# A change to a kernel

A Trainium2 kernel in raw Bass. Each change is traced through the code before it is run; then its result is given, and at the end why.

## The inputs

From the reference program:

~~~python
kernel_name = 'mk_adj_ffn_d1_adj_r2_6eced2'
~~~

The reference program's inputs, by name, type and shape:

~~~text
x: float32 [2048, 512]
adj: float32 [2048, 2048]
L0_ffn_shared_w1: float32 [1024, 512]
L0_ffn_shared_w2: float32 [512, 1024]
L0_ffn_expert_w1: float32 [8, 1024, 512]
L0_ffn_expert_w2: float32 [8, 512, 1024]
L0_ffn_router_w: float32 [8, 512]
L0_ffn_ln_gamma: float32 [512]
L0_ffn_ln_beta: float32 [512]
~~~

## The kernel

This version passes the check below. Parts that the changes do not touch are left out, as marked.

~~~python
from contextlib import ExitStack
import concourse.bass as bass
from concourse import mybir
ALU = mybir.AluOpType
ACT = mybir.ActivationFunctionType
F32 = mybir.dt.float32
F16 = mybir.dt.float16
BF16 = mybir.dt.bfloat16
I32 = mybir.dt.int32
AX_X = mybir.AxisListType.X
ds = bass.ds
P = 128
N = 2048
D = 512
F = 1024
E = 8
UNITS = E + 1
NT = N // P
DB = D // P
# ... lines 20 to 37 left out
CH = CHUNKS // MACROS
KINDS = CH + 1
# ... lines 40 to 45 stand in the diff
        def sb(name, shape, dt):
            return ctx.enter_context(nc.sbuf_tensor(name, shape, dt))
        def sem(name):
            return ctx.enter_context(nc.semaphore(name))
        x1_dram = nc.dram_tensor("x1_scratch", [N, D], F32, kind="Internal").ap()
# ... lines 51 to 57 stand in the diff
        o = 0
        s_hi = region[:, o:o + NT * REST]; o += NT * REST
# ... lines 60 to 70 left out
        zf = zreg[:, :].bitcast(F32)
# ... lines 72 to 75 left out
        work = sb("work", [P, 12288], F16)
        HL = Y_GROUPS[0][1] * P
        hl_z = work[:, 0:4 * G0_COLS].rearrange("p (b h n) -> p b h n", b=2, h=2)
        hl = work[:, 0:4 * HL].rearrange("p (b h n) -> p b h n", b=2, h=2)
        at = work[:, 4 * HL:8 * HL].bitcast(F32).rearrange("p (b n) -> p b n", b=2)
        raw = work[:, 6144:6144 + 4096].bitcast(F32).rearrange("p (b n) -> p b n", b=2)
        tern = work[:, 10240:12288].rearrange("p (b n) -> p b n", b=2)
# ... lines 83 to 89 stand in the diff
        hb = sb("hb", [P, 2, 2 * D], F16)
        ident = sb("ident", [P, P], F16)
        ident2 = sb("ident2", [P, P], F16)
        tri = sb("tri", [P, P], F16)
        ones = sb("ones", [P, P], F16)
        st4 = sb("st4", [P, UNROLL, 6], F32)
# ... lines 96 to 112 left out
        taken = [11 * D + 2 * BASE_W]
        def late(shape, dt=F32):
            n = 1
            for v in shape:
                n *= v
            words = n if dt != F16 else n // 2
            v = zf[:, taken[0]:taken[0] + words]
            taken[0] += words
            v = v.bitcast(dt) if dt != F32 else v
            return v.rearrange("p (a b) -> p a b", a=shape[0]) if len(shape) == 2 else v
        lg = late([NT, E])
        lg2 = late([2, E])
        mx = late([NT])
        ex = late([NT, E])
# ... lines 127 to 148 stand in the diff
        acc = [bank[i][:, :] for i in range(8)]
        pst = [bank[6][:, :].bitcast(F16), bank[7][:, :].bitcast(F16)]
        ps_ht = bank[6][:, :].bitcast(F16)
# ... lines 152 to 157 stand in the diff
        t_loaded = [sem(f"t_loaded{i}") for i in range(2)]
        consts = sem("consts")
# ... lines 160 to 188 left out
        x1_stored = sem("x1_stored")
# ... lines 190 to 196 left out
        hlo_ok = sem("hlo_ok")
# ... lines 198 to 200 left out
        pads_stored = sem("pads_stored")
# ... lines 202 to 207 left out
        tr2_ok = sem("tr2_ok")
        ht_ok = sem("ht_ok")
        m1_ok = sem("m1_ok")
# ... lines 211 to 217 left out
        y_stored = [sem("y_stored0"), sem("y_stored1")]
# ... lines 219 to 224 left out
        hot_ok = sem("hot_ok")
        cnt_ok = sem("cnt_ok")
# ... lines 227 to 240 stand in the diff
        x1_t = x1_dram.rearrange("(t p) d -> p t d", p=P)
        w1_c = w1.rearrange("u (c b p) d -> (u c) p b d", b=2, p=P)
# ... lines 243 to 258 left out
        def _(sp):
# ... lines 260 to 284 left out
            sp.dma_start(gb[:, 0, :], gamma.rearrange("(a d) -> a d", a=1).to_broadcast([P, D])).then_inc(small_in, 16)
            sp.dma_start(gb[:, 1, :], beta.rearrange("(a d) -> a d", a=1).to_broadcast([P, D])).then_inc(small_in, 16)
            sp.dma_start(rt[:, :, :], router_t.rearrange("(b p) e -> p b e", p=P)).then_inc(small_in, 16)
            def load_w(chunk, b, first):
                q, kind, c = chunk
# ... lines 290 to 325 left out
            def load_shared(n, b):
                sp.wait_ge(h_stored[b], slot_count(n, b) + 16)
                sp.dma_start(hrow[:, b, :], h_dram[ds(n * P, P), :]).then_inc(hrow_in[b], 16)
            def load_base(n, b):
                sp.dma_start(s2bc[:, b, :], s2_dram[0:1, :].to_broadcast([P, D])).then_inc(s2_in[b], 16)
                sp.dma_start(base_t[:, b, 0:D], x1_dram[ds(n * P, P), :]).then_inc(base_in[b], 16)
            sp.wait_ge(tr_ok, 2 * CHUNKS)
            for b in range(2):
                load_shared(b, b)
            sp.wait_ge(s2_stored, 16)
# ... lines 336 to 355 stand in the diff
                    u = sp.value_load(unit[0:1, ds(NT + 2 * i + b, 1)], min_val=0, max_val=UNITS - 1)
                    sp.wait_ge(y_ok, NT - 1 + 2 * i + b)
                    sp.dma_start(s2bc[:, b, :], s2_dram[ds(u, 1), :].to_broadcast([P, D])).then_inc(s2_in[b], 16)
            u = sp.value_load(unit[0:1, TILES - 1:TILES], min_val=0, max_val=UNITS - 1)
            sp.wait_ge(y_ok, TILES - 2)
            sp.dma_start(s2bc[:, 0, :], s2_dram[ds(u, 1), :].to_broadcast([P, D])).then_inc(s2_in[0], 16)
        @block.gpsimd
        def _(pool):
            def pool_wait(s, value):
                pool.wait_ge(s, value)
                pool.sem_inc(pool_waits, 1)
            nc.gpsimd.memset(ident[:], 0.0).then_inc(const0, 1)
            nc.gpsimd.memset(ident2[:], 0.0).then_inc(const0, 1)
            nc.gpsimd.memset(ones[:], 1.0).then_inc(const0, 1)
            pool.wait_ge(const0, 3)
            nc.gpsimd.affine_select(out=ident[:], in_=ident[:], compare_op=ALU.not_equal, fill=1.0, base=0,
                                    pattern=[[-1, P]], channel_multiplier=1).then_inc(consts, 1)
            nc.gpsimd.affine_select(out=ident2[:], in_=ident2[:], compare_op=ALU.not_equal, fill=2.0 * A_SCALE,
# ... lines 374 to 386 stand in the diff
            def sum_rest(i, s):
                pool.wait_ge(a_loaded[s], 16 * i + 16)
                pool.wait_ge(t_loaded[s % 2], 32 * i + 16 * (s // 2) + 16)
                nc.gpsimd.tensor_tensor(a_in[:, s, G0_COLS:N], a_in[:, s, G0_COLS:N], t_in[:, s % 2, G0_COLS:N],
                                        ALU.add).then_inc(rest_ok, 1)
            def round_roots(i, last):
# ... lines 393 to 400 left out
                if not last:
                    x_root(i + 1)
            x_root(0)
            sum_rest(0, 0)
# ... lines 405 to 411 stand in the diff
                        pool.wait_ge(ln_var, 2 * t + 2 * r + b + 1)
                        nc.gpsimd.tensor_tensor(rb[:, b, 1:2], rb[:, b, 0:1], power[:, 0:1], ALU.pow).then_inc(ln_root, 1)
                for b in range(2):
                    pool.wait_ge(ln_normed, t + b + 1)
                    nc.gpsimd.tensor_tensor(xb[:, b, :], xb[:, b, :], gb[:, 0, :], ALU.mult).then_inc(h_seq, 1)
                    pool.wait_ge(h_seq, t + b + 1)
                    nc.gpsimd.tensor_tensor(xb[:, b, :], xb[:, b, :], gb[:, 1, :], ALU.add).then_inc(h_ok, 1)
                for b in range(2):
                    pool.wait_ge(hhi_ok, t + b + 1)
                    nc.gpsimd.tensor_tensor(hb[:, b, D:2 * D], xb[:, b, :], hb[:, b, 0:D],
                                            ALU.subtract).then_inc(hlo_ok, 1)
                for b in range(2):
                    pool_wait(hlo_ok, t + b + 1)
                    pool.dma_start(h_dram[ds((t + b) * P, P), :], hb[:, b, :]).then_inc(h_stored[b], 16)
# ... lines 426 to 448 stand in the diff
                pool_wait(idx_ok[use], n - NT + 1)
                return bass.IndirectOffsetOnAxis(ap=at_, axis=0)
            def gather_h(n, b):
                pool.indirect_dma_start(out=hrow[:, b, :], out_offset=None, in_=h_dram,
                                        in_offset=tokens(n, b, 0)).then_inc(hrow_got[b], 16)
            def gather_base(n, b):
                pool.indirect_dma_start(out=base_t[:, b, :], out_offset=None, in_=base_dram,
                                        in_offset=tokens(n, b, 1)).then_inc(base_got[b], 16)
            def scatter(n, b):
                pool_wait(y_ok, n + 1)
                pool.indirect_dma_start(out=out, out_offset=tokens(n, b, 2), in_=o_t[:, b, :], in_offset=None,
                                        bounds_check=N - 1, oob_is_err=False).then_inc(out_stored[b], 16)
            def turn(n, b):
                pool_wait(tr2_ok, n + 2)
                gather_h(n + 3, 1 - b)
                scatter(n, b)
# ... lines 465 to 470 stand in the diff
            with pool.Fori(0, (ROUTED_TILES - 3) // 2) as i:
                for b in range(2):
                    turn(NT + 2 * i + b, b)
            scatter(TILES - 3, 0)
            gather_base(TILES - 1, 0)
            scatter(TILES - 2, 1)
            scatter(TILES - 1, 0)
            for b in range(2):
                pool.wait_ge(out_stored[b], 16 * ((ROUTED_TILES + 1 - b) // 2))
        @block.scalar
        def _(act):
# ... lines 482 to 502 left out
            def sums(chunk, b):
                q, kind, c = chunk
# ... lines 505 to 510 left out
            def store_w(chunk, b):
                q, kind, c = chunk
                act.wait_ge(tr_ok, q + 1)
                dst = w1t if kind == 1 else w2t
                nc.scalar.activation(dst[:, ds(c * CHUNK, CHUNK)], pst[b], ACT.Copy).then_inc(wt_ok, 1)
# ... lines 516 to 529 left out
            def high(g, J, b, first=False):
# ... lines 531 to 534 left out
                nc.scalar.activation(hl[:, b, 0, 0:nc_], at[:, b, 0:nc_], ACT.Copy, scale=A_SCALE).then_inc(athi_ok, 1)
            def macro(g, m, first, norm_t=None, x1_from=None):
                for s in range(STEPS):
# ... lines 538 to 540 left out
                    if isinstance(m, int) and m == 8 and s == LAG:
                        act.wait_ge(x1_stored, 32)
# ... lines 543 to 555 left out
            def h_high(t, b):
                act.wait_ge(h_ok, t + 1)
                if not (isinstance(t, int) and t < 2):
                    act.wait_ge(h_stored[b], slot_count(t, b))
                nc.scalar.activation(hb[:, b, 0:D], xb[:, b, :], ACT.Copy).then_inc(hhi_ok, 1)
            def store_x1(g, xg):
                t0, count = Y_GROUPS[g]
                act.wait_ge(x1_ok, t0 + count)
                act.dma_start(x1_t[:, t0:t0 + count, :], xg).then_inc(x1_stored, 16)
# ... lines 565 to 573 left out
            with act.Fori(10, MACROS) as m:
# ... lines 575 to 577 left out
                store_w(later(MACROS - 1, s), s % 2)
# ... lines 579 to 589 stand in the diff
                    if lead >= 1:
                        act.wait_ge(h1lo_ok, 2 * n + half - 1)
                    cols = slice(half * 512, half * 512 + 512)
                    nc.scalar.activation(h1[:, cols], pre[:, cols], ACT.Silu).then_inc(h1_ok, 1)
                    if lead >= 2:
                        act.wait_ge(m2_ok, n - 1)
                    act.wait_ge(h1_ok, 2 * n + half + 1)
                    nc.scalar.activation(h1hl[:, b, 0, cols], h1[:, cols], ACT.Copy, scale=U_SCALE).then_inc(h1hi_ok, 1)
# ... lines 598 to 638 stand in the diff
        def _(dve):
# ... lines 640 to 646 stand in the diff
                        xh_seq, XOPS * batch + 2 * s + 1)
                dve.sem_inc(dve_waits, 1)
                nc.vector.bn_aggr(mv4[:, s, :], st4[:, s, :]).then_inc(xh_seq, 1)
            def x_normed(batch):
                dve.wait_ge(xh_seq, XOPS * batch + 2 * UNROLL)
                nc.vector.tensor_scalar(r4[:, 0, :], mv4[:, :, 1], EPS, None, ALU.add).then_inc(xv_ok, 1)
# ... lines 653 to 655 left out
                for s in range(UNROLL):
                    xs = xhat[:, ds(UNROLL * batch + s, 1), :].rearrange("p a d -> p (a d)")
                    nc.vector.tensor_scalar(xs, xs, mv4[:, s, 0:1], r4[:, 2, s:s + 1],
                                            ALU.subtract, ALU.mult).then_inc(xh_seq, 1)
            def sum_s(i, s):
# ... lines 661 to 663 left out
                nc.vector.tensor_tensor(a_in[:, s, 0:G0_COLS], a_in[:, s, 0:G0_COLS], t_in[:, s % 2, 0:G0_COLS],
                                        ALU.add).then_inc(sum_ok, 1)
            def finish(i, s):
# ... lines 667 to 670 left out
                def step(ins):
                    n[0] += 1
                    chained(ins, deg_seq, DEG * j + n[0])
# ... lines 674 to 716 left out
            nc.vector.tensor_scalar(dinvz[:, :], dinv[:, :], 0.5 / A_SCALE, None, ALU.mult).then_inc(dinvz_ok, 1)
            def z_low(g):
                t0, count, banks = Z_GROUPS[g]
                dve.wait_ge(z_acc, g + 1)
                for k in range(count):
                    dve.wait_ge(zhi_ok, t0 + k + 1)
                    nc.vector.scalar_tensor_tensor(out=z_lo[:, t0 + k, :], in0=acc[banks[k]],
                                                   scalar=dinvz[:, t0 + k:t0 + k + 1], in1=z_hi[:, t0 + k, :],
                                                   op0=ALU.mult, op1=ALU.subtract).then_inc(zlo_ok, 1)
            def ternary(chunk, b, base, done, first=False):
                q, kind, c = chunk
                n = [done]
                def step(ins):
                    n[0] += 1
                    chained(ins, w_seq, base + n[0])
                dve.wait_ge(abs_ok, 2 * q + 2)
                if kind == 1:
                    k, width, scale = 2, D, s1[:, ds(2 * c, 2)]
                    step(nc.vector.tensor_scalar(scale, asum[:, b, 0:2], 1.0 / width, QMIN, ALU.mult, ALU.max))
                else:
                    k, width, scale = 1, F, s2[:, ds(c, 1)]
# ... lines 738 to 743 left out
                for a in range(k):
                    cols = slice(a * width, (a + 1) * width)
                    step(nc.vector.tensor_scalar(tern[:, b, cols], raw[:, b, cols], thr[:, b, 1, a:a + 1], None, ALU.is_lt))
                for a in range(k):
                    cols = slice(a * width, (a + 1) * width)
                    ins = nc.vector.scalar_tensor_tensor(out=tern[:, b, cols], in0=raw[:, b, cols],
# ... lines 750 to 767 left out
            def norm_part(part, t, b):
# ... lines 769 to 772 left out
                x1b, base = xb[:, b, :], 5 * (t - b)
                mean, var = mvb[:, b, 0:1], mvb[:, b, 1:2]
                if part == 0:
                    src = x1
                    base = base + 2 * b
                else:
                    dve.wait_ge(ln_root, 2 * (t - b) + 2 * (part - 1) + b + 1)
# ... lines 780 to 785 left out
                    base = base + 4 + 3 * b + 1
# ... lines 787 to 790 left out
                nc.vector.tensor_scalar(rb[:, b, 0:1], var, EPS, None, ALU.add).then_inc(ln_var, 1)
            def norm_parts(part, t):
                for b in range(2):
                    norm_part(part, t + b, b)
            def low(g, J, b):
                nc_ = Y_GROUPS[g][1] * P
                dve.wait_ge(athi_ok, J + 1)
                nc.vector.scalar_tensor_tensor(out=hl[:, b, 1, 0:nc_], in0=at[:, b, 0:nc_], scalar=A_SCALE,
                                               in1=hl[:, b, 0, 0:nc_], op0=ALU.mult, op1=ALU.subtract).then_inc(atlo_ok, 1)
# ... lines 800 to 811 left out
            def x1_of_group(g, xg):
# ... lines 813 to 816 left out
                for k in range(count):
                    nc.vector.scalar_tensor_tensor(out=xg[:, k, :], in0=acc[k], scalar=1.0 / (A_SCALE * U_SCALE),
                                                   in1=x_rows[:, k, :], op0=ALU.mult, op1=ALU.add).then_inc(x1_ok, 1)
# ... lines 820 to 840 left out
            def tile(n, b, shared, lead, u):
                for half in range(2):
                    dve.wait_ge(m1_ok, n + 1)
                    if lead >= 1:
                        dve.wait_ge(h1_ok, 2 * n + half - 1)
                    nc.vector.tensor_tensor(
                        pre[:, half * 512:(half + 1) * 512].rearrange("p (f t) -> p f t", f=4),
# ... lines 848 to 871 stand in the diff
                dve.wait_ge(m2_ok, n + 1)
                dve.wait_ge(s2_in[b], slot_count(n, b) + 16)
                if shared:
                    dve.wait_ge(base_in[b], slot_count(n, b) + 16)
                else:
                    dve.wait_ge(base_got[b], slot_count(n - NT, b) + 16)
                    if lead >= 2:
                        dve.wait_ge(out_stored[b], slot_count(n - NT, b))
                chained(nc.vector.scalar_tensor_tensor(out=s2bc[:, b, :], in0=ps_y[b][:, :], scalar=1.0 / U_SCALE,
                                                       in1=s2bc[:, b, :], op0=ALU.mult, op1=ALU.mult), y_seq, n + 1)
                if shared:
                    nc.vector.tensor_tensor(base_t[:, b, 0:D], base_t[:, b, 0:D], s2bc[:, b, :],
                                            ALU.add).then_inc(y_ok, 1)
# ... lines 885 to 912 stand in the diff
                chained(ins, rt_seq, q[0])
            dve.wait_ge(l_ok, NT)
            rs_(nc.vector.memset(rank[:, :, 0:1], 0.0))
# ... lines 916 to 963 stand in the diff
            tile(NT, 0, False, 2, load_unit(NT))
            tile(NT + 1, 1, False, 2, load_unit(NT + 1))
            output(NT, 0, False, 0)
            tile(NT + 2, 0, False, 2, load_unit(NT + 2))
            output(NT + 1, 1, False, 1)
            with dve.Fori(NT // 2 + 1, TILES // 2 - 1) as i:
# ... lines 970 to 979 left out
        def _(pe):
            def parts(dst, a_hi, a_lo, b_hi, b_lo, start):
                nc.tensor.matmul(dst, a_hi, b_hi, start=start, stop=False, skip_group_check=True)
                nc.tensor.matmul(dst, a_hi, b_lo, start=False, stop=False, skip_group_check=True)
                return nc.tensor.matmul(dst, a_lo, b_hi, start=False, stop=False, skip_group_check=True)
            def block_j(j, s, start):
                pe.wait_ge(u_ok, 2 * j + 2)
                for k in range(Z_GROUPS[0][1]):
                    c = slice(k * P, (k + 1) * P)
# ... lines 989 to 995 stand in the diff
                    t = t0 + k
                    if k < len(left):
                        pe.wait_ge(zlo_ok, left[k])
                    last = nc.tensor.matmul(acc[banks[k]], ident2[:, :], u[:, t * D:(t + 1) * D], start=start,
                                            stop=False, skip_group_check=True)
                return last
            def turn_w(chunk, b, first):
                q, kind, c = chunk
# ... lines 1004 to 1006 left out
                for k in range(8):
                    dst = (k % 4) * 2 + k // 4 if kind == 1 else k
                    last = nc.tensor.transpose(pst[b][:, dst * P:(dst + 1) * P], tern[:, b, k * P:(k + 1) * P], ident[:, :])
                last.then_inc(tr_ok, 1)
# ... lines 1011 to 1037 left out
            def macro(g, m, first):
                t0, count = Y_GROUPS[g]
                for s in range(STEPS):
# ... lines 1041 to 1053 left out
                    for k in range(count):
# ... lines 1055 to 1059 left out
                        last = parts(acc[k], hl[:, b, 0, c], hl[:, b, 1, c], zj_hi, zj_lo, first and s == 0)
                    last.then_inc(p2_step, 1)
# ... lines 1062 to 1069 left out
            def rows_to_columns(n, b, shared):
                if shared:
                    pe.wait_ge(hrow_in[b], slot_count(n, b) + 16)
                else:
                    pe.wait_ge(hrow_got[b], slot_count(n - NT, b) + 16)
                if not (isinstance(n, int) and n == 0):
                    pe.wait_ge(ht_ok, n)
# ... lines 1077 to 1083 stand in the diff
                for f in range(FB):
                    for d in range(DB):
                        w = w1t[:, ds(u * (4 * CHUNK) + (f // 2) * CHUNK + d * 2 * P + (f % 2) * P, P)]
# ... lines 1087 to 1102 stand in the diff
            def second_product(n, b, lead, u):
                pe.wait_ge(h1lo_ok, 2 * n + 2)
                if lead >= 2:
                    pe.wait_ge(y_ok, n - 1)
                for f in range(FB):
                    w = w2t[:, ds(u * (4 * CHUNK), 4 * CHUNK)].rearrange("p (d f c) -> p f d c", d=DB, f=FB)[:, f, :, :]
                    for h in range(2):
                        last = nc.tensor.matmul(ps_y[b][:, :].rearrange("p (d c) -> p d c", d=DB),
                                                h1hl[:, b, h, f * P:(f + 1) * P], w,
# ... lines 1112 to 1143 stand in the diff
            def routed_turn(n, b):
                first_product(n, b, 2, load_unit(n))
                rows_to_columns(n + 1, 1 - b, False)
                second_product(n - 1, 1 - b, 2, load_unit(n - 1))
            rows_to_columns(NT, 0, False)
            first_product(NT, 0, 2, load_unit(NT))
# ... lines 1150 to 1179 left out
~~~

## The check

Each version is built for the chip and then run in the instruction-level simulator with its race detector on. The run must end, and the outputs must be finite and agree with the reference within bounds. A version can fail by a data race, a semaphore race, a deadlock, NaN or inf, wrong values, a read of memory that it has not written, or a refusal by the build. The simulator fills memory that was never written with NaN and refuses most reads of bytes that still belong to an earlier tile.

## Change 1, to the kernel above

~~~diff
--- before.py
+++ after.py
@@ -40,6 +40,8 @@
 ROUTED_TILES = N // P + E - 1
 TILES = NT + ROUTED_TILES
 BASE_W = D + 1
+RING = 4
+AHEAD = RING - 1
 PAD = N
 def build(nc, x, adj, adj_t, w1, w2, router_t, gamma, beta, out):
     with ExitStack() as ctx:
@@ -51,7 +53,6 @@
         h_dram = nc.dram_tensor("h_scratch", [N + P, 2 * D], F16, kind="Internal").ap()
         base_dram = nc.dram_tensor("base_scratch", [N + P, BASE_W], F32, kind="Internal").ap()
         s2_dram = nc.dram_tensor("s2_scratch", [UNITS, D], F32, kind="Internal").ap()
-        list_dram = nc.dram_tensor("list_scratch", [P * ROUTED_TILES, 1], I32, kind="Internal").ap()
         region = sb("region", [P, 2 * CHUNKS * CHUNK], F16)
         w1t = region[:, 0:CHUNKS * CHUNK]
         w2t = region[:, CHUNKS * CHUNK:2 * CHUNKS * CHUNK]
@@ -83,7 +84,7 @@
         pre = work[:, 0:2048].bitcast(F32)
         h1 = work[:, 2048:4096].bitcast(F32)
         h1hl = work[:, 4096:8192].rearrange("p (b h n) -> p b h n", b=2, h=2)
-        ht = work[:, 8192:10240].rearrange("p (b n) -> p b n", b=2)
+        ht = [work[:, 8192:9216], work[:, 9216:10240], zf[:, 4 * D:5 * D].bitcast(F16), zf[:, 5 * D:6 * D].bitcast(F16)]
         hrow = work[:, 10240:12288].rearrange("p (b n) -> p b n", b=2)
         gb = sb("gb", [P, 2, D], F32)
         xb = sb("xb", [P, 2, D], F32)
@@ -127,22 +128,25 @@
         se = late([NT])
         gate = late([NT])
         hot = late([NT, E])
-        hot16 = late([NT, E], F16)
+        hot16 = late([NT + 1, E], F16)
         seen = late([NT, E])
-        cnt = late([NT + 1, E])
         til = late([3, E])
         tili = late([2, E], I32)
         rank = late([NT, E])
         sel = late([NT, E])
         rr = late([3, NT])
-        ri = late([4, NT], I32)
+        ri = late([3, NT], I32)
         lst = late([ROUTED_TILES], I32)
         tacc = late([ROUTED_TILES])[0:1, :]
         rtr = late([DB, E])
         zero_row = zf[:, 0:BASE_W]
-        tok = sb("tok", [P, NT], I32)
-        padl = sb("padl", [P, ROUTED_TILES], I32)
-        tn = sb("tn", [1, ROUTED_TILES], F32)
+        lane_hot = zf[:, 2 * D:4 * D].bitcast(F16).rearrange("p (t l) -> p t l", t=NT)
+        taken[0] = 6 * D
+        tile_tok = late([NT, ROUTED_TILES], F16)
+        lane_no = late([P])
+        tile_no = late([ROUTED_TILES])
+        tok_pad = late([NT])
+        assert taken[0] <= 7 * D
         idx = sb("idx", [P, 6], I32)
         unit = sb("unit", [1, TILES], I32)
         bank = [ctx.enter_context(nc.psum_tensor(f"bank{i}", [P, 512], F32)) for i in range(8)]
@@ -152,6 +156,9 @@
         ps_h = [[bank[0], bank[1]], [bank[2], bank[3]]]
         ps_y = [bank[4], bank[5]]
         ps_r = bank[7]
+        CNT0, LIST0 = 64, 256
+        ps_cnt = bank[7][:, CNT0:CNT0 + (NT + 1) * E].rearrange("p (t e) -> p t e", e=E)
+        ps_list = bank[7][:, LIST0:LIST0 + ROUTED_TILES]
         x_in = [sem("x_in0"), sem("x_in1")]
         small_in = sem("small_in")
         a_loaded = [sem(f"a_loaded{i}") for i in range(4)]
@@ -227,14 +234,15 @@
         rt_seq = sem("rt_seq")
         slots_ok = sem("slots_ok")
         unit_ok = sem("unit_ok")
-        scat = sem("scat")
         zero_ok = sem("zero_ok")
         pool_waits = sem("pool_waits")
         dve_waits = sem("dve_waits")
         idx_ok = [sem("idx_ok_h"), sem("idx_ok_base"), sem("idx_ok_out")]
         gate_ok = sem("gate_ok")
         gate_stored = sem("gate_stored")
-        list_in = sem("list_in")
+        route_consts = sem("route_consts")
+        list_ok = sem("list_ok")
+        lst_ok = sem("lst_ok")
         adj_j = adj.rearrange("(j p) n -> j p n", p=P)
         adjt_j = adj_t.rearrange("(j p) n -> j p n", p=P)
         x_t = x.rearrange("(t p) d -> p t d", p=P)
@@ -336,20 +344,22 @@
             sp.wait_ge(x1_stored, 16 * 3)
             for b in range(2):
                 load_base(b, b)
-            sp.wait_ge(tr2_ok, 1)
-            load_shared(2, 0)
-            def shared_loads(i, last=False):
+            def next_shared(n, b):
+                sp.wait_ge(tr2_ok, n - 1)
+                load_shared(n, b)
+            def next_base(n, b, i):
+                sp.wait_ge(y_stored[b], 16 * i)
+                load_base(n, b)
+            for n in range(2, AHEAD + 2):
+                next_shared(n, n % 2)
+            with sp.Fori(1, (NT - AHEAD - 1) // 2 + 1) as i:
                 for b in range(2):
-                    if not (last and b):
-                        sp.wait_ge(tr2_ok, 2 * i + b)
-                        load_shared(2 * i + b + 1, 1 - b)
-                    sp.wait_ge(y_stored[b], 16 * i)
-                    load_base(2 * i + b, b)
-            with sp.Fori(1, NT // 2 - 1) as i:
-                shared_loads(i)
-            shared_loads(NT // 2 - 1, True)
-            sp.wait_ge(scat, 16 * NT)
-            sp.dma_start(lst[:, :], list_dram.rearrange("(p n) a -> p (n a)", p=P)).then_inc(list_in, 16)
+                    next_base(2 * i + b, b, i)
+                    next_shared(2 * i + b + AHEAD, (b + AHEAD) % 2)
+            for n in range(NT - AHEAD, NT):
+                if n + AHEAD < NT:
+                    next_shared(n + AHEAD, (n + AHEAD) % 2)
+                next_base(n, n % 2, n // 2)
             sp.wait_ge(unit_ok, 1)
             with sp.Fori(0, ROUTED_TILES // 2) as i:
                 for b in range(2):
@@ -374,13 +384,9 @@
                                     base=0, pattern=[[-1, P]], channel_multiplier=1).then_inc(consts, 1)
             nc.gpsimd.affine_select(out=tri[:], in_=ones[:], compare_op=ALU.is_gt, fill=0.0, base=0,
                                     pattern=[[1, P]], channel_multiplier=-1).then_inc(consts, 1)
-            nc.gpsimd.iota(tok[:, :], pattern=[[P, NT]], base=0, channel_multiplier=1).then_inc(consts, 1)
-            nc.gpsimd.iota(padl[:, :], pattern=[[0, ROUTED_TILES]], base=PAD, channel_multiplier=1).then_inc(consts, 1)
-            nc.gpsimd.iota(tn[:, :], pattern=[[1, ROUTED_TILES]], base=0, channel_multiplier=0,
-                           allow_small_or_imprecise_dtypes=True).then_inc(consts, 1)
             nc.gpsimd.memset(unit[:, 0:NT], 0).then_inc(consts, 1)
             nc.gpsimd.memset(power[:, :], -0.5).then_inc(consts, 1)
-            pool.wait_ge(consts, 8)
+            pool.wait_ge(consts, 5)
             def x_root(batch):
                 pool.wait_ge(xv_ok, batch + 1)
                 nc.gpsimd.tensor_tensor(r4[:, 1, :], r4[:, 0, :], power[:, :], ALU.pow).then_inc(xr_ok, 1)
@@ -405,7 +411,6 @@
             with pool.Fori(0, NT // UNROLL - 1) as i:
                 round_roots(i, False)
             round_roots(NT // UNROLL - 1, True)
-            pool.dma_start(list_dram.rearrange("(p n) a -> p (n a)", p=P), padl[:, :]).then_inc(pads_stored, 16)
             def norm_pair(t):
                 for r in range(2):
                     for b in range(2):
@@ -426,23 +431,23 @@
             pool.wait_ge(small_in, 48)
             with pool.Fori(0, NT // 2) as i:
                 norm_pair(2 * i)
+            pool.wait_ge(hlo_ok, NT)
+            nc.gpsimd.iota(lane_no, pattern=[[1, P]], base=0, channel_multiplier=0,
+                           allow_small_or_imprecise_dtypes=True).then_inc(route_consts, 1)
+            nc.gpsimd.iota(tile_no, pattern=[[1, ROUTED_TILES]], base=0, channel_multiplier=0,
+                           allow_small_or_imprecise_dtypes=True).then_inc(route_consts, 1)
+            nc.gpsimd.iota(tok_pad, pattern=[[P, NT]], base=-PAD, channel_multiplier=1,
+                           allow_small_or_imprecise_dtypes=True).then_inc(route_consts, 1)
             for b in range(2):
                 pool.wait_ge(h_stored[b], 16 * NT // 2)
-            pool.wait_ge(hlo_ok, NT)
+            pool.wait_ge(x1_stored, 48)
             nc.gpsimd.memset(zero_row, 0.0).then_inc(zero_ok, 1)
             pool.wait_ge(zero_ok, 1)
             pool.dma_start(h_dram[N:N + P, :], zero_row[:, 0:D].bitcast(F16)).then_inc(pads_stored, 16)
             pool.dma_start(base_dram[N:N + P, :], zero_row).then_inc(pads_stored, 16)
-            pool.wait_ge(slots_ok, 1)
-            pool.wait_ge(pads_stored, 48)
-            for t in range(NT):
-                pool.indirect_dma_start(
-                    out=list_dram, out_offset=bass.IndirectOffsetOnAxis(ap=ri[:, 3, t:t + 1], axis=0),
-                    in_=tok[:, t:t + 1], in_offset=None).then_inc(scat, 16)
-            pool.wait_ge(list_in, 16)
-            pool.wait_ge(gate_stored, 16)
-            for b in range(2):
-                pool.wait_ge(y_stored[b], 16 * NT // 2)
+            pool.wait_ge(pads_stored, 32)
+            pool.wait_ge(lst_ok, 1)
+            pool.wait_ge(tr2_ok, NT)
             def tokens(n, b, use):
                 at_ = idx[:, 2 * use + b:2 * use + b + 1]
                 nc.gpsimd.tensor_copy(at_, lst[:, ds(n - NT, 1)]).then_inc(idx_ok[use], 1)
@@ -465,6 +470,10 @@
                 gather_base(n + 2, b)
             for b in range(2):
                 gather_h(NT + b, b)
+            pool.wait_ge(gate_stored, 16)
+            for b in range(2):
+                pool_wait(y_stored[b], 16 * NT // 2)
+            for b in range(2):
                 gather_base(NT + b, b)
             pool_wait(tr2_ok, NT + 1)
             gather_h(NT + 2, 0)
@@ -579,11 +588,11 @@
             for b in range(2):
                 h_high(10 + b, b)
             store_x1(2, xg_z)
-            def columns(n, b, lead):
+            def columns(n, r, used):
                 act.wait_ge(tr2_ok, n + 1)
-                if lead >= 2:
-                    act.wait_ge(m1_ok, n - 1)
-                nc.scalar.activation(ht[:, b, :], ps_ht, ACT.Copy).then_inc(ht_ok, 1)
+                if used is not None:
+                    act.wait_ge(m1_ok, used)
+                nc.scalar.activation(ht[r], ps_ht, ACT.Copy).then_inc(ht_ok, 1)
             def tile(n, b, lead):
                 for half in range(2):
                     act.wait_ge(pre_ok, 2 * n + half + 1)
@@ -598,41 +607,42 @@
             def shared_store(n, b):
                 act.wait_ge(y_ok, n + 1)
                 act.dma_start(base_dram[ds(n * P, P), 0:D], base_t[:, b, 0:D]).then_inc(y_stored[b], 16)
-            columns(0, 0, 0)
-            columns(1, 1, 1)
-            tile(0, 0, 0)
-            columns(2, 0, 2)
-            tile(1, 1, 1)
-            shared_store(0, 0)
+            def shared_tile(n, r, cols=(), high=None):
+                for c in cols[:1]:
+                    columns(*c)
+                tile(n, r % 2, min(n, 2) if isinstance(n, int) else 2)
+                if not (isinstance(n, int) and n == 0):
+                    shared_store(n - 1, (r + 1) % 2)
+                for c in cols[1:]:
+                    columns(*c)
+                if high is not None:
+                    for b in range(2):
+                        h_high(high + b, b)
+            columns(0, 0, None)
             for b in range(2):
                 h_high(12 + b, b)
-            for n in range(2, 6):
-                columns(n + 1, (n + 1) % 2, 2)
-                tile(n, n % 2, 2)
-                shared_store(n - 1, (n - 1) % 2)
-                if n == 4:
-                    for b in range(2):
-                        h_high(14 + b, b)
-            with act.Fori(3, NT // 2 - 1) as i:
-                for b in range(2):
-                    columns(2 * i + b + 1, 1 - b, 2)
-                    tile(2 * i + b, b, 2)
-                    shared_store(2 * i + b - 1, 1 - b)
-            columns(NT - 1, 1, 2)
-            tile(NT - 2, 0, 2)
-            shared_store(NT - 3, 1)
-            tile(NT - 1, 1, 2)
-            shared_store(NT - 2, 0)
-            shared_store(NT - 1, 1)
+            shared_tile(0, 0, [(1, 1, None)])
+            shared_tile(1, 1, [(2, 2, None), (3, 3, None)], 14)
+            shared_tile(2, 2, [(4, 0, 1), (5, 1, 2)])
+            shared_tile(3, 3, [(6, 2, 3)])
+            with act.Fori(1, NT // RING - 1) as i:
+                for r in range(RING):
+                    n = RING * i + r
+                    shared_tile(n, r, [(n + AHEAD, (r + AHEAD) % RING, n + AHEAD - RING + 1)])
+            shared_tile(NT - 4, 0, [(NT - 1, 3, NT - 4)])
+            shared_tile(NT - 3, 1)
             act.wait_ge(l_ok, NT + 1)
             nc.scalar.activation(ex[:, :, :], lg[:, :, :], ACT.Exp).then_inc(e_ok, 1)
+            shared_tile(NT - 2, 2)
             act.wait_ge(gate_ok, 1)
             act.dma_start(base_dram[0:N, D:D + 1].rearrange("(t p) a -> p (t a)", p=P), gate,
                           allow_slow_non_contiguous=True).then_inc(gate_stored, 16)
-            columns(NT, 0, 2)
+            shared_tile(NT - 1, 3)
+            shared_store(NT - 1, 1)
+            columns(NT, 0, NT - 1)
             with act.Fori(NT // 2, TILES // 2) as i:
                 for b in range(2):
-                    columns(2 * i + b + 1, 1 - b, 2)
+                    columns(2 * i + b + 1, 1 - b, 2 * i + b)
                     tile(2 * i + b, b, 2)
             tile(TILES - 1, 0, 2)
         @block.vector
@@ -640,7 +650,7 @@
             def chained(ins, s, value):
                 ins.then_inc(s, 1)
                 dve.wait_ge(s, value)
-            dve.wait_ge(consts, 8)
+            dve.wait_ge(consts, 5)
             def x_stats(batch, s):
                 t = UNROLL * batch + s
                 chained(nc.vector.bn_stats(st4[:, s, :], xhat[:, ds(t, 1), :].rearrange("p a d -> p (a d)")),
@@ -848,24 +858,23 @@
                         ps_h[b][half][:, :].rearrange("p (f t) -> p f t", f=4),
                         s1[:, ds(u * FB + half * 4, 4)].rearrange("p (f a) -> p f a", a=1).to_broadcast([P, 4, P]),
                         ALU.mult).then_inc(pre_ok, 1)
-                if shared:
-                    route(n, b)
                 for half in range(2):
                     dve.wait_ge(h1hi_ok, 2 * n + half + 1)
                     cols = slice(half * 512, half * 512 + 512)
                     nc.vector.scalar_tensor_tensor(out=h1hl[:, b, 1, cols], in0=h1[:, cols], scalar=U_SCALE,
                                                    in1=h1hl[:, b, 0, cols], op0=ALU.mult,
                                                    op1=ALU.subtract).then_inc(h1lo_ok, 1)
-            def route(n, b):
+            def route(n):
                 k = [0]
                 def step(ins):
                     k[0] += 1
                     chained(ins, l_seq, LO * n + k[0])
                 row = lambda v: v[:, ds(n, 1), :].rearrange("p a e -> p (a e)")
                 dve.wait_ge(r_ok, n + 1)
-                step(nc.vector.tensor_copy(lg2[:, 0, :], ps_r[:, 2 * E:3 * E]))
-                step(nc.vector.tensor_tensor(lg2[:, 1, :], ps_r[:, E:2 * E], lg2[:, 0, :], ALU.add))
-                step(nc.vector.tensor_tensor(row(lg), ps_r[:, 0:E], lg2[:, 1, :], ALU.add))
+                part = [ps_r[:, k * E:(k + 1) * E] for k in range(3)]
+                step(nc.vector.tensor_copy(lg2[:, 0, :], part[2]))
+                step(nc.vector.tensor_tensor(lg2[:, 1, :], part[1], lg2[:, 0, :], ALU.add))
+                step(nc.vector.tensor_tensor(row(lg), part[0], lg2[:, 1, :], ALU.add))
                 step(nc.vector.tensor_reduce(mx[:, ds(n, 1)], row(lg), AX_X, ALU.max))
                 nc.vector.tensor_scalar(row(hot), row(lg), mx[:, ds(n, 1)], None, ALU.is_equal).then_inc(l_ok, 1)
             def output(n, b, shared, lead):
@@ -885,28 +894,27 @@
                 else:
                     nc.vector.scalar_tensor_tensor(out=o_t[:, b, :], in0=s2bc[:, b, :], scalar=base_t[:, b, D:D + 1],
                                                    in1=base_t[:, b, 0:D], op0=ALU.mult, op1=ALU.add).then_inc(y_ok, 1)
-            tile(0, 0, True, 0, 0)
-            norm_parts(0, 12)
-            tile(1, 1, True, 1, 0)
-            norm_parts(1, 12)
-            output(0, 0, True, 0)
-            norm_parts(2, 12)
-            tile(2, 0, True, 2, 0)
-            output(1, 1, True, 1)
-            tile(3, 1, True, 2, 0)
+            def shared_tile(n, r, routes=()):
+                lead = min(n, 2) if isinstance(n, int) else 2
+                tile(n, r % 2, True, lead, 0)
+                if not (isinstance(n, int) and n == 0):
+                    output(n - 1, (r + 1) % 2, True, lead)
+                for t in routes:
+                    route(t)
+            for part in range(3):
+                norm_parts(part, 12)
             norm_parts(0, 14)
-            output(2, 0, True, 2)
+            shared_tile(0, 0, [0])
             norm_parts(1, 14)
-            tile(4, 0, True, 2, 0)
+            shared_tile(1, 1, [1, 2])
             norm_parts(2, 14)
-            output(3, 1, True, 2)
-            tile(5, 1, True, 2, 0)
-            output(4, 0, True, 2)
-            with dve.Fori(3, NT // 2) as i:
-                tile(2 * i, 0, True, 2, 0)
-                output(2 * i - 1, 1, True, 2)
-                tile(2 * i + 1, 1, True, 2, 0)
-                output(2 * i, 0, True, 2)
+            shared_tile(2, 2, [3, 4])
+            shared_tile(3, 3, [5, 6])
+            with dve.Fori(1, NT // RING - 1) as i:
+                for r in range(RING):
+                    n = RING * i + r
+                    shared_tile(n, r, [n + AHEAD])
+            shared_tile(NT - 4, 0, [NT - 1])
             q = [0]
             def rs_(ins):
                 q[0] += 1
@@ -916,48 +924,50 @@
             for e in range(1, E):
                 rs_(nc.vector.tensor_tensor(rank[:, :, e:e + 1], rank[:, :, e - 1:e], hot[:, :, e - 1:e], ALU.max))
             rs_(nc.vector.tensor_tensor(seen[:, :, :], hot[:, :, :], rank[:, :, :], ALU.is_gt))
-            nc.vector.tensor_copy(hot16[:, :, :], seen[:, :, :]).then_inc(hot_ok, 1)
+            rs_(nc.vector.memset(hot16[:, NT:NT + 1, :], 0.0))
+            nc.vector.tensor_copy(hot16[:, 0:NT, :], seen[:, :, :]).then_inc(hot_ok, 1)
             nc.vector.tensor_tensor(lg[:, :, :], lg[:, :, :],
                                     mx.rearrange("p (t a) -> p t a", a=1).to_broadcast([P, NT, E]),
                                     ALU.subtract).then_inc(l_ok, 1)
-            output(NT - 1, 1, True, 2)
+            shared_tile(NT - 3, 1)
             dve.wait_ge(cnt_ok, 1)
-            nt_e = NT * E
-            rs_(nc.vector.tensor_copy(rank[:, :, :], ps_r[:, 0:nt_e].rearrange("p (t e) -> p t e", e=E)))
-            rs_(nc.vector.memset(cnt[:, 0, :], 0.0))
-            for t in range(NT):
-                rs_(nc.vector.tensor_tensor(cnt[:, t + 1, :], ps_r[:, nt_e + t * E:nt_e + (t + 1) * E], cnt[:, t, :], ALU.add))
-            rs_(nc.vector.tensor_tensor(rank[:, :, :], rank[:, :, :], cnt[:, 0:NT, :], ALU.add))
-            rs_(nc.vector.tensor_scalar(til[:, 0, :], cnt[:, NT, :], float(P - 1), None, ALU.add))
+            rs_(nc.vector.tensor_scalar(til[:, 0, :], ps_cnt[:, NT, :], float(P - 1), None, ALU.add))
             rs_(nc.vector.tensor_copy(tili[:, 0, :], til[:, 0, :]))
             rs_(nc.vector.tensor_scalar(tili[:, 1, :], tili[:, 0, :], 7, None, ALU.logical_shift_right))
             rs_(nc.vector.tensor_copy(til[:, 1, :], tili[:, 1, :]))
             rs_(nc.vector.memset(til[:, 2, 0:1], 0.0))
             for e in range(1, E):
                 rs_(nc.vector.tensor_tensor(til[:, 2, e:e + 1], til[:, 2, e - 1:e], til[:, 1, e - 1:e], ALU.add))
-            rs_(nc.vector.tensor_tensor(sel[:, :, :], seen[:, :, :], rank[:, :, :], ALU.mult))
+            rs_(nc.vector.tensor_scalar(til[:, 0, :], til[:, 2, :], float(P), None, ALU.mult))
+            rs_(nc.vector.tensor_tensor(sel[:, :, :], ps_cnt[:, 0:NT, :], til[:, 0:1, :].to_broadcast([P, NT, E]),
+                                        ALU.add))
+            rs_(nc.vector.tensor_tensor(sel[:, :, :], sel[:, :, :], seen[:, :, :], ALU.mult))
             rs_(nc.vector.tensor_reduce(rr[:, 0, :], sel[:, :, :], AX_X, ALU.add))
-            rs_(nc.vector.tensor_tensor(sel[:, :, :], seen[:, :, :],
-                                        til[:, 2:3, :].to_broadcast([P, NT, E]), ALU.mult))
-            rs_(nc.vector.tensor_reduce(rr[:, 1, :], sel[:, :, :], AX_X, ALU.add))
             rs_(nc.vector.tensor_copy(ri[:, 0, :], rr[:, 0, :]))
             rs_(nc.vector.tensor_scalar(ri[:, 1, :], ri[:, 0, :], P - 1, None, ALU.bitwise_and))
             rs_(nc.vector.tensor_scalar(ri[:, 2, :], ri[:, 0, :], 7, None, ALU.logical_shift_right))
-            rs_(nc.vector.tensor_copy(rr[:, 2, :], ri[:, 1, :]))
-            rs_(nc.vector.tensor_copy(rr[:, 0, :], ri[:, 2, :]))
-            rs_(nc.vector.scalar_tensor_tensor(out=rr[:, 2, :], in0=rr[:, 2, :], scalar=float(ROUTED_TILES),
-                                               in1=rr[:, 0, :], op0=ALU.mult, op1=ALU.add))
-            rs_(nc.vector.tensor_tensor(rr[:, 2, :], rr[:, 2, :], rr[:, 1, :], ALU.add))
-            nc.vector.tensor_copy(ri[:, 3, :], rr[:, 2, :]).then_inc(slots_ok, 1)
+            rs_(nc.vector.tensor_copy(rr[:, 1:3, :], ri[:, 1:3, :]))
+            col = lambda k, width: rr[:, k, :].rearrange("p (t a) -> p t a", a=1).to_broadcast([P, NT, width])
+            every = lambda v, width: v.rearrange("p (a l) -> p a l", a=1).to_broadcast([P, NT, width])
+            dve.wait_ge(route_consts, 3)
+            nc.vector.tensor_tensor(lane_hot, every(lane_no, P), col(1, P), ALU.is_equal).then_inc(slots_ok, 1)
+            rs_(nc.vector.tensor_tensor(tile_tok, every(tile_no, ROUTED_TILES), col(2, ROUTED_TILES), ALU.is_equal))
+            nc.vector.tensor_tensor(tile_tok, tile_tok,
+                                    tok_pad.rearrange("p (t a) -> p t a", a=1).to_broadcast([P, NT, ROUTED_TILES]),
+                                    ALU.mult).then_inc(slots_ok, 1)
+            shared_tile(NT - 2, 2)
+            dve.wait_ge(list_ok, 1)
+            nc.vector.tensor_scalar(lst, ps_list, float(PAD), None, ALU.add).then_inc(lst_ok, 1)
             dve.wait_ge(e_ok, 1)
             rs_(nc.vector.tensor_reduce(se, ex[:, :, :], AX_X, ALU.add))
             nc.vector.reciprocal(gate, se).then_inc(gate_ok, 1)
-            dve.wait_ge(consts, 8)
-            rs_(nc.vector.memset(tacc[:, :], 0.0))
+            rs_(nc.vector.memset(tacc, 0.0))
             for e in range(E):
-                rs_(nc.vector.scalar_tensor_tensor(out=tacc[:, :], in0=tn[:, :], scalar=til[0:1, 2, e:e + 1],
-                                                   in1=tacc[:, :], op0=ALU.is_ge, op1=ALU.add))
-            nc.vector.tensor_copy(unit[:, NT:TILES], tacc[:, :]).then_inc(unit_ok, 1)
+                rs_(nc.vector.scalar_tensor_tensor(out=tacc, in0=tile_no[0:1, :], scalar=til[0:1, 2, e:e + 1],
+                                                   in1=tacc, op0=ALU.is_ge, op1=ALU.add))
+            nc.vector.tensor_copy(unit[:, NT:TILES], tacc).then_inc(unit_ok, 1)
+            shared_tile(NT - 1, 3)
+            output(NT - 1, 1, True, 2)
             dve.wait_ge(unit_ok, 1)
             def load_unit(n):
                 return dve.value_load(unit[0:1, ds(n, 1)], min_val=0, max_val=UNITS - 1)
@@ -989,7 +999,7 @@
                     last = parts(acc[k], hl_z[:, s % 2, 0, c], hl_z[:, s % 2, 1, c], u_hi[:, ds(j * D, D)],
                                  u_lo[:, ds(j * D, D)], start)
                 last.then_inc(p1_step, 1)
-            pe.wait_ge(consts, 8)
+            pe.wait_ge(consts, 5)
             def add_identity(g, u, start, tiles=None, left=()):
                 t0, count, banks = Z_GROUPS[g]
                 for k in tiles or range(count):
@@ -1077,7 +1087,8 @@
                 for k in range(2 * DB):
                     last = nc.tensor.transpose(ps_ht[:, k * P:(k + 1) * P], hrow[:, b, k * P:(k + 1) * P], ident[:, :])
                 last.then_inc(tr2_ok, 1)
-            def first_product(n, b, lead, u):
+            def first_product(n, r, lead, u):
+                b = r % 2
                 pe.wait_ge(ht_ok, n + 1)
                 if lead >= 2:
                     pe.wait_ge(pre_ok, 2 * n - 2)
@@ -1087,16 +1098,17 @@
                         for h in range(2):
                             c = (h * DB + d) * P
                             last = nc.tensor.matmul(ps_h[b][f // 4][:, (f % 4) * P:(f % 4 + 1) * P], w,
-                                                    ht[:, b, c:c + P], start=(f % 4 == 0 and d == 0 and h == 0),
+                                                    ht[r][:, c:c + P], start=(f % 4 == 0 and d == 0 and h == 0),
                                                     stop=False, skip_group_check=True)
                 last.then_inc(m1_ok, 1)
-            def logits(n, b):
+            def logits(n, r):
+                pe.wait_ge(ht_ok, n + 1)
                 if not (isinstance(n, int) and n == 0):
                     pe.wait_ge(l_ok, n)
                 for d in range(DB):
                     for h in range(2):
                         c = (h * DB + d) * P
-                        last = nc.tensor.matmul(ps_r[:, 0:3 * E], ht[:, b, c:c + P],
+                        last = nc.tensor.matmul(ps_r[:, 0:3 * E], ht[r][:, c:c + P],
                                                 r3[:, d, :, :].rearrange("p a e -> p (a e)"),
                                                 start=(d == 0 and h == 0), stop=False, skip_group_check=True)
                 last.then_inc(r_ok, 1)
@@ -1112,32 +1124,55 @@
                                                 start=(f == 0 and h == 0), stop=False, skip_group_check=True)
                 last.then_inc(m2_ok, 1)
             pe.wait_ge(wt_ok, 2 * CHUNKS)
-            def shared_turn(n, b, lead, second=True):
-                first_product(n, b, lead, 0)
-                rows_to_columns(n + 1, 1 - b, True)
-                logits(n, b)
-                if second:
-                    second_product(n - 1, 1 - b, 0 if lead < 2 or lead == 3 else 2, 0)
+            def shared_first(n, r):
+                first_product(n, r, min(n, 2) if isinstance(n, int) else 2, 0)
+            def shared_second(n, r):
+                second_product(n, r % 2, min(n, 2) if isinstance(n, int) else 2, 0)
             rows_to_columns(0, 0, True)
             pe.wait_ge(x1_ok, NT)
             pe.wait_ge(r3_ok, 1)
-            shared_turn(0, 0, 0, False)
-            shared_turn(1, 1, 1)
-            shared_turn(2, 0, 3)
-            shared_turn(3, 1, 2)
-            with pe.Fori(2, NT // 2 - 1) as i:
-                for b in range(2):
-                    shared_turn(2 * i + b, b, 2)
-            shared_turn(NT - 2, 0, 2)
-            first_product(NT - 1, 1, 2, 0)
-            logits(NT - 1, 1)
-            second_product(NT - 2, 0, 2, 0)
-            second_product(NT - 1, 1, 2, 0)
+            shared_first(0, 0)
+            rows_to_columns(1, 1, True)
+            logits(0, 0)
+            for n in range(1, RING):
+                shared_first(n, n)
+                rows_to_columns(2 * n, 0, True)
+                shared_second(n - 1, n - 1)
+                logits(2 * n - 1, (2 * n - 1) % RING)
+                if 2 * n + 1 < RING + AHEAD:
+                    rows_to_columns(2 * n + 1, 1, True)
+                logits(2 * n, 2 * n % RING)
+            with pe.Fori(1, NT // RING - 1) as i:
+                for r in range(RING):
+                    n = RING * i + r
+                    shared_first(n, r)
+                    rows_to_columns(n + AHEAD, (r + AHEAD) % 2, True)
+                    shared_second(n - 1, (r + 3) % RING)
+                    logits(n + AHEAD, (r + AHEAD) % RING)
+            shared_first(NT - 4, 0)
+            rows_to_columns(NT - 1, 1, True)
+            shared_second(NT - 5, 3)
+            logits(NT - 1, 3)
+            shared_first(NT - 3, 1)
             pe.wait_ge(hot_ok, 1)
-            hot_all = hot16[:, :, :].rearrange("p t e -> p (t e)")
-            nc.tensor.matmul(ps_r[:, 0:NT * E], tri[:, :], hot_all, start=True, stop=True, skip_group_check=True)
-            nc.tensor.matmul(ps_r[:, NT * E:2 * NT * E], ones[:, :], hot_all, start=False, stop=True,
-                             skip_group_check=True).then_inc(cnt_ok, 1)
+            hot_all = hot16.rearrange("p t e -> p (t e)")
+            nc.tensor.matmul(ps_r[:, CNT0:CNT0 + (NT + 1) * E], tri[:, :], hot_all, start=True, stop=False,
+                             skip_group_check=True)
+            for t in range(1, NT + 1):
+                last = nc.tensor.matmul(ps_r[:, CNT0 + t * E:CNT0 + (NT + 1) * E], ones[:, :],
+                                        hot_all[:, 0:(NT + 1 - t) * E], start=False, stop=t == NT, skip_group_check=True)
+            last.then_inc(cnt_ok, 1)
+            shared_second(NT - 4, 0)
+            shared_first(NT - 2, 2)
+            shared_second(NT - 3, 1)
+            pe.wait_ge(slots_ok, 2)
+            for t in range(NT):
+                last = nc.tensor.matmul(ps_list, lane_hot[:, t, :], tile_tok[:, t, :], start=t == 0, stop=t == NT - 1,
+                                        skip_group_check=True)
+            last.then_inc(list_ok, 1)
+            shared_first(NT - 1, 3)
+            shared_second(NT - 2, 2)
+            shared_second(NT - 1, 3)
             pe.wait_ge(unit_ok, 1)
             def load_unit(n):
                 return pe.value_load(unit[0:1, ds(n, 1)], min_val=0, max_val=UNITS - 1)
~~~

### Trace

1. Hunks in order.
 - Constants: RING=4, AHEAD=3.
 - `list_dram` is dropped.
 - `ht` becomes four slots: two in `work`, two in zf 4D:6D.
 - `late` drops `cnt`, gives `hot16` NT+1 rows and `ri` three. lane_hot goes to zf 2D:4D; tile_tok, lane_no, tile_no and tok_pad go from 6D.
 - Bank 7 gains ps_cnt at column 64 and ps_list at column 256.
 - Semaphores: `scat` and `list_in` go; `route_consts`, `list_ok` and `lst_ok` come.
 - SP: the shared and base load schedule is rewritten.
 - Pool: consts drop from 8 to 5, the list scatter goes, iotas move after the norms, and waits move.
 - ACT: columns run up to three tiles ahead.
 - DVE: routing is split from tile, and the list is built by one-hot products.
 - PE: logits run ahead, with the count matmuls reworked and list matmuls added.

2. Constants: NT = 2048/128 = 16, ROUTED_TILES = 16+7 = 23, TILES = 39. `late` adds tile_tok 16·23/2 = 184 words, lane_no 128, tile_no 23 and tok_pad 16. That is 351 words from 3072 to 3423, under 7D = 3584, so the assert holds. ps_cnt covers columns 64 to 199 and ps_list 256 to 278, both inside 512. lane_hot is 2048 F16 = 1024 words = 2D, which matches.

3. Consts: three affine_selects are printed, plus two memsets on `unit` and `power`. Three iotas with increments were removed and 8-3 = 5. The waits in pool, dve and pe all read 5.

4. Do the counts come out right? The `tri` matmul starts the group at column 64, clearing the bank's bits. It writes columns 64 to 199 and so sets their bits. Each `ones` matmul for t adds `hot_all[:, 0:(NT+1-t)*E]` at tile offset t, so tile t' receives the totals of tiles 0..t'-1. Row NT of hot16 is zeroed, so ps_cnt[:, NT] is the grand total. PE waits `hot_ok`, which follows every DVE read of ps_r by `route`. The DVE reads of ps_cnt precede `slots_ok`, and PE waits `slots_ok` 2 before the list matmuls. Bank 7 is thus not shared between engines at once.

5. Are list values exact? tok_pad is token-2048, from -2048 to -1, and F16 holds each exactly. One nonzero product lands per filled slot; empty slots give 0, and adding PAD gives 2048. Rows from N on of h_dram and base_dram are zeroed, and the scatter has `bounds_check=N - 1, oob_is_err=False`. The list arithmetic closes.

6. How does Fori treat its end? `sp.Fori(0, ROUTED_TILES // 2)` covers units NT..NT+21 = 16..37 and is followed by an explicit load for TILES-1 = 38. The old `pe.Fori(2, NT // 2 - 1)` ends at tile 13 and is followed by `shared_turn(NT - 2, ...)`. The end is exclusive.

7. SP, first trips. `range(2, AHEAD + 2)` loads hrow for tiles 2, 3, 4 after `tr2_ok` 1, 2, 3. Each guards the reuse of slot n%2, because tile n-2 has been transposed once tr2_ok reaches n-1. The loop is `Fori(1, (NT - AHEAD - 1) // 2 + 1)`: (16-3-1)//2+1 = 7, so i = 1..6. At i=1: base 2, hrow 5, base 3, hrow 6. At i=3: base 6, hrow 9, base 7, hrow 10.

8. SP, last trip. At i=6, b=0: base 12 and hrow 15. At b=1: `next_base(13, 1, 6)`, then `next_shared(2*6 + 1 + 3, (1+3)%2)` = `next_shared(16, 0)`. Tile 16 is not a shared tile. It waits `tr2_ok` 15, which PE can supply. Then load_shared waits `h_stored[0]` at `slot_count(16, 0) + 16`.

9. Can that wait be met? The body of `slot_count` is left out, but its uses fix it for these slots. load_shared(0, 0) must wait for the first store. h_high(t, b) waits `h_stored[b]` at slot_count(t, b), meaning all stores of earlier tiles in that slot. So it counts 16 per earlier tile in the slot: slot_count(16, 0) = 16·8 = 128, and the wait is for 144. The increments of `h_stored[b]` come from `pool.dma_start(h_dram[ds((t + b) * P, P), :], ...)` in norm_pair, whose loop `Fori(0, NT // 2)` runs eight times. h_stored[0] therefore ends at 8·16 = 128, and Pool's own `pool.wait_ge(h_stored[b], 16 * NT // 2)` confirms 128 as the final value. The pad store to h_dram raises `pads_stored`, not h_stored. So 144 never arrives.

10. Does SP reach that point? base 13 needs y_stored[1] at 96, the stores of tiles 1, 3, 5, 7, 9 and 11. Their bases and hrows were issued earlier in the loop, so progress that far is possible if the early tiles run. The early order on the other engines is then the question. ACT does columns 0, h_high 12/13, columns 1, tile 0, columns 2. PE does first(0), transpose 1, logits 0, first(1), transpose 2, second(0), logits 1, transpose 3. DVE does norm 12, tile 0, route 0, then norm 14, tile 1, output 0, routes 1 and 2. ACT's columns(3) needs tr2_ok 4, which needs hrow 3 (tr2_ok 2) and l_ok 1 for logits(1); DVE's route(0) gives the latter. No earlier cycle shows in the printed lines.

11. What hangs downstream? The tail `range(NT - AHEAD, NT)` would issue bases 13, 14 and 15, but SP is stuck before it. Base 14 is never loaded, so DVE's output(14) waits for `base_in[0]` at 128 and stays. y_ok 15 never comes, ACT's shared_store(14) stops, and Pool stops at y_stored. The tail's base 13 would also be a second load of a tile that i=6 already loaded, which agrees that the loop runs one trip too far.

12. Other places. ht slots: columns(4, 0, 1) waits m1_ok 1, so first_product(0) has read slot 0. logits(0) precedes first_product(1) on PE, but columns(4) also waits `tr2_ok` 5, and transpose 4 follows logits(0) there. zf 4D:6D against `xg_z`: its extent is left out, so no race is claimed. zero_row now waits `x1_stored` 48.

13. Weighing: the list and count rework traces cleanly. The SP loop's trip at i=6 asks for shared tile 16 and waits for 144 on a semaphore that ends at 128, on every schedule. The forecast is a hang, with SP stopped and the other engines queued behind it.

Verdict before the run: it deadlocks (chance of passing: 4 in 100).

### Result

The version deadlocked.

~~~text
DeadlockException: Deadlock detected!
simulate(): machine quiescent with 5 timeline(s) still parked — deadlock:
  The program has branches, so an instruction said to be still to come may never run.
  Core 0: SP is stuck at I-10774 (FusedRegOps, just before kernel.py:336): h_stored0 (Sem151) is 128 and must be >= 144. Everything found on this core that adds to it has run; PL I-869 (DMACopy, kernel.py:430) is the last in program order.
  Core 0: ACT is stuck at I-2294 (DMACopy, kernel.py:609): y_ok (Sem177) is 14 and must be >= 15. DVE I-4836 (TensorTensor, kernel.py:892) would add 1, but comes 2 instructions after I-4833, where DVE is stuck; 8 more instructions would add to it.
  Core 0: PL is stuck at I-909 (EventSemaphore, just before kernel.py:453): y_stored0 (Sem178) is 112 and must be >= 128. ACT I-2294 (DMACopy, kernel.py:609) would add 16, but ACT is stuck at it.
  Core 0: PE is stuck at I-8907 (EventSemaphore, just before kernel.py:1100): ht_ok (Sem169) is 16 and must be >= 17. ACT I-2299 (Activation, kernel.py:595) would add 1, but comes 3 instructions after I-2294, where ACT is stuck; 2 more instructions would add to it.
  Core 0: DVE is stuck at I-4833 (EventSemaphore, just before kernel.py:889): s2_in0 (Sem158) is 112 and must be >= 128. SP I-587 (DMACopy, kernel.py:338) adds 16 on each pass of its loop, and SP is stuck in that loop at I-10774; 3 more instructions would add to it.
~~~

## Trying a fix

Steps 8 and 9 found it: SP's i=6 trip requests shared tile 16, waiting for `h_stored0` 144 where 128 is final. Shortening only the loop would omit hrow 15 and base 12, so the tail must start at tile 12; that also removes step 11's repeated base 13.

~~~diff
--- before.py
+++ after.py
@@ -353,9 +353,9 @@
             for n in range(2, AHEAD + 2):
                 next_shared(n, n % 2)
-            with sp.Fori(1, (NT - AHEAD - 1) // 2 + 1) as i:
+            with sp.Fori(1, (NT - AHEAD - 1) // 2) as i:
                 for b in range(2):
                     next_base(2 * i + b, b, i)
                     next_shared(2 * i + b + AHEAD, (b + AHEAD) % 2)
-            for n in range(NT - AHEAD, NT):
+            for n in range(NT - AHEAD - 1, NT):
                 if n + AHEAD < NT:
                     next_shared(n + AHEAD, (n + AHEAD) % 2)
~~~

The loop now issues bases 2 to 11 and hrows 5 to 14; the tail issues hrow 15, then bases 12 to 15. Hrow 15 waits for `tr2_ok` 14, which needs no base 12, and for `h_stored1` 128, its final value. The failed run had already passed the list work and reached output 14. The remaining risk is the routed phase, where Pool's moved waits and the reused `ht` slots have not yet been exercised; their printed counts agree. Chance of passing: 87 in 100.

The patched version passed the check.

The patched version passed, so the early part and the routed phase both complete in the simulator; it was not run on a chip. The patch cures the fault: no shared load past tile 15 is requested, and the load-ahead distance of three stays. It gives up nothing of the change.

The forecast's "Pool's moved waits" had "not yet been exercised" is false in part: Pool had already passed `pool.wait_ge(lst_ok, 1)`, `pool.wait_ge(tr2_ok, NT)` and the `gate_stored` wait.

## Why change 1 failed

The deciding rule comes from the code and the message: a wait on `h_stored[0]` can be met only if enough stores add to it. Loads 5 to 15 are eleven, and a loop that issues two per trip cannot issue exactly eleven. In the earlier kernel `if not (last and b)` skipped the surplus load.

A chip would hang too (not run): the Trainium skill's page on debugging hangs names unsatisfiable semaphore waits as a cause.

The trace in hindsight. The forecast of the trace was right. Steps 8 and 9 decided it. Step 9 worked out `slot_count`, whose body is left out, from its uses; the message bears out its count.

Step 11 is false in one place: "DVE's output(14) waits for `base_in[0]` at 128". The wait on `s2_in[b]` stands before it, and DVE is stuck there.

Step 10 also misplaces norm 14 on DVE: the code runs its part 0 before tile 0, part 1 between route 0 and tile 1, and part 2 after route 2. Its "Their bases and hrows were issued earlier in the loop" is false for base 1 and hrows 1 and 3, which SP issues before the loop. The forecast does not rest on either point. The failing run settles step 10's doubt about the early order: SP got as far as i = 6, b = 1. Step 12 left the extent of `xg_z` open; the patched version passed with the race detector on, which shows no race there but not the extent.

To carry over. When a load-ahead distance in a paired loop changes, run the last trip by hand and check that every tile index requested exists and that its semaphore's final total reaches the wait. An odd number of remaining loads cannot fill a loop that issues two per trip.
